# A change to a kernel

A Trainium2 kernel in Tile for eight cores. Each change is traced through the code before it is run; then its result is given, and at the end why.

## The inputs

From the reference program:

~~~python
kernel_name = 'mk_sandwich_d1_jaxref_r8_be3f50'
~~~

The reference program's inputs, by name, type and shape, before any split over the cores:

~~~text
L0_attn_x: bfloat16 [8, 1024, 128]
L0_attn_Wq: bfloat16 [512, 128]
L0_attn_Wk: bfloat16 [512, 128]
L0_attn_Wv: bfloat16 [512, 128]
L0_attn_Wo: bfloat16 [128, 512]
L0_ffn_router_prob: bfloat16 [4, 256, 4]
L0_ffn_norm_w: bfloat16 [128]
L0_ffn_norm_b: bfloat16 [128]
L0_ffn_q_w: bfloat16 [128, 128]
L0_ffn_q_b: bfloat16 [128]
L0_ffn_k_w: bfloat16 [128, 128]
L0_ffn_k_b: bfloat16 [128]
L0_ffn_v_w: bfloat16 [128, 128]
L0_ffn_v_b: bfloat16 [128]
L0_ffn_o_w: bfloat16 [128, 128]
L0_ffn_o_b: bfloat16 [128]
~~~

## The kernel

This version passes the check below.

~~~python
import numpy as np
import ml_dtypes
from concourse import mybir
import concourse.bass as bass
F32 = mybir.dt.float32
BF = mybir.dt.bfloat16
ALU = mybir.AluOpType
ACTF = mybir.ActivationFunctionType
AX = mybir.AxisListType
EPS = 1e-5
SHIFT_SLACK = 60.0 * 128.0 ** 0.5
def input_shard_spec():
    return {"L0_attn_x": (("core_a", "core_b", "hbm"), None, None)}
C_IDENT, C_PERM, C_PLACE, C_HMASK, C_TRI, C_CENTER = 0, 128, 256, 512, 516, 644
C_END = C_CENTER + 512
def _consts():
    ident = np.eye(128, dtype=np.float32)
    perm = np.zeros((128, 128), np.float32)
    for j in range(128):
        perm[j ^ 8, j] = 1.0
    place = np.zeros((2, 128, 128), np.float32)
    for g in range(2):
        for h in range(4):
            for r in range(16):
                place[g, 64 * g + 16 * h + r, 32 * h + r] = 1.0
    hmask = np.zeros((128, 4), np.float32)
    for h in range(4):
        hmask[32 * h:32 * h + 32, h] = 1.0
    tri = np.zeros((128, 2, 64), np.float32)
    for a in range(2):
        for p in range(64):
            tri[: min(128, 2 * p + a + 1), a, p] = 1.0
    center = np.zeros((128, 4, 128), np.float32)
    for e in range(4):
        m = 128 >> e
        center[:m, e, :] = -1.0 / 128.0
        center[:m, e, :m] += np.eye(m)
    mats = np.concatenate([ident, perm, place[0], place[1], hmask, tri.reshape(128, 128),
                           center.reshape(128, 512)], axis=1)
    small = np.zeros((128, 8), np.float32)
    for e in range(4):
        small[: 128 >> e, e] = 1.0
    for h in range(4):
        small[32 * h + 16, 4] = 1.0
    small[:, 5] = -0.5
    d = np.arange(128) % 32
    inv = 1.0 / 10000.0 ** (2.0 * d / 64.0)
    ang = inv[:, None] * np.arange(1024)[None, :]
    sign = np.where((np.arange(128) % 64) < 32, -1.0, 1.0)[:, None]
    cos = np.cos(ang).reshape(128, 4, 1, 256)
    sin = (np.sin(ang) * sign).reshape(128, 4, 1, 256)
    rope = np.concatenate([cos, sin], axis=2)
    bf = ml_dtypes.bfloat16
    return mats.astype(bf), small.astype(np.float32), rope.astype(bf)
class _Buf:
    def __init__(self, kind, pool, bufs, shape, dt):
        self.kind, self.pool, self.bufs, self.shape, self.dt = kind, pool, bufs, shape, dt
        self.ops, self.tile = [], None
    def alloc(self):
        self.tile = self.pool.tile(self.shape, self.dt, name=self.kind, tag=self.kind, bufs=self.bufs)
    def __getitem__(self, k):
        return self.tile[k]
class _Op:
    def __init__(self, engs, fn, ready, anchor, name):
        self.engs, self.fn, self.ready, self.anchor, self.name = engs, fn, ready, anchor, name
        self.preds, self.succs, self.bufs = {}, {}, []
        self.end = self.eng = None
UNITS = [(0, 0), (1, 0), (0, 1), (1, 1), (0, 2), (0, 3), (1, 2), (2, 0), (3, 0), (1, 3), (2, 1), (3, 1), (2, 2), (3, 2), (2, 3), (3, 3)]
ALL2 = [("2", e, g, [j]) for j in range(0, 8) for e, g in ((0, 0), (0, 1), (1, 0))]
ALL2 += [("2", 2, 0, [j, j + 1]) for j in (0, 2, 4, 6)]
ALL2 += [("2", 3, 0, [0, 1, 2, 3]), ("2", 3, 0, [4, 5, 6, 7])]
LAG, RESERVE, RATE, T0, DT = 8, 8, (4, 6, 2, 4), 9.0, 1.1
ROT = 1
GROUP = 2
LAT = {"P": 0.22, "A": 0.2, "V": 0.16, "G": 0.14, "D": 1.9}
BIAS = {"P": 0.0, "A": 0.3, "V": 0.6, "G": 0.0, "D": 0.0}
SELF = {"P": 0.0, "A": 0.06, "V": 0.07, "G": 0.07, "D": 0.0}
class _Graph:
    def __init__(self):
        self.ops, self.writer, self.readers = [], {}, {}
    def op(self, engs, fn, r=(), w=(), ready=0.0, anchor=None, name=""):
        o = _Op(engs, fn, ready, anchor, name)
        for k in list(r) + list(w):
            b = k[0] if isinstance(k, tuple) else k
            if isinstance(b, _Buf) and b not in o.bufs:
                o.bufs.append(b)
                b.ops.append(o)
        for k in r:
            if k in self.writer:
                o.preds[self.writer[k]] = 1
            self.readers.setdefault(k, {})[o] = 1
        for k in w:
            if k in self.writer:
                o.preds[self.writer[k]] = 1
            o.preds.update(self.readers.get(k, {}))
            self.writer[k] = o
            self.readers[k] = {}
        o.preds.pop(o, None)
        for p in o.preds:
            p.succs[o] = 1
        self.ops.append(o)
        return o
    def schedule(self, horizon):
        ops = self.ops
        for o in reversed(ops):
            c = min(o.engs.values())
            lst = (o.anchor if o.anchor is not None else horizon) - (0.0 if o.anchor is not None else c)
            for s in o.succs:
                lst = min(lst, s.lst - c - 0.2)
            o.lst = lst
        free = {"P": 0.0, "A": 0.0, "V": 0.0, "G": 0.0, "D": 0.0}
        allocs = {}
        todo = list(ops)
        order = []
        npred = {o: len(o.preds) for o in ops}
        avail = [o for o in ops if not npred[o]]
        ndone = 0
        while avail:
            best = {}
            for o in avail:
                slot = 0.0
                for b in o.bufs:
                    prev = allocs.setdefault(b.kind, [])
                    if b not in prev and len(prev) >= b.bufs:
                        slot = max([slot] + [99e9 if x.end is None else x.end + LAT[x.eng] for x in prev[-b.bufs].ops])
                if slot > 1e9:
                    continue
                opt = None
                for e, c in o.engs.items():
                    t = max(o.ready, slot, free[e])
                    for p in o.preds:
                        t = max(t, p.end + (SELF[e] if p.eng == e else LAT[p.eng]))
                    if opt is None or t + c + BIAS[e] < opt[0] + opt[2] + BIAS[opt[1]]:
                        opt = (t, e, c)
                best.setdefault(opt[1], []).append((opt[0], o.lst, opt[2], o))
            assert best, [o.name or hex(id(o)) for o in avail]
            pick = None
            for e, cand in best.items():
                t0 = min(x[0] for x in cand)
                x = min((x for x in cand if x[0] <= t0 + 0.1), key=lambda x: (x[1], x[0]))
                if pick is None or x[0] < pick[1][0]:
                    pick = (e, x)
            e, (t, _, c, o) = pick
            o.eng, o.start, o.end = e, t, t + c
            free[e] = o.end
            o.new = [b for b in o.bufs if b not in allocs[b.kind]]
            for b in o.new:
                allocs[b.kind].append(b)
            order.append(o)
            avail.remove(o)
            for s in o.succs:
                npred[s] -= 1
                if not npred[s]:
                    avail.append(s)
        assert len(order) == len(ops), [o.name for o in ops if o.end is None][:20]
        return order
def kernel(tc, ins, outs):
    nc = tc.nc
    out = outs[0]
    PS = bass.MemoryType.PSUM
    mats_np, small_np, rope_np = _consts()
    mats_d = nc.inline_tensor(mats_np, "k_mats")
    small_d = nc.inline_tensor(small_np, "k_small")
    rope_d = nc.inline_tensor(rope_np.reshape(128, 2048), "k_rope")
    with (
        tc.tile_pool(name="const", bufs=1) as cp,
        tc.tile_pool(name="work", bufs=2) as wp,
        tc.tile_pool(name="ps_s", bufs=2, space=PS) as ps_s,
        tc.tile_pool(name="ps_mm", bufs=2, space=PS) as ps_mm,
        tc.tile_pool(name="ps_a1", bufs=1, space=PS) as ps_a1,
        tc.tile_pool(name="ps_a2", bufs=1, space=PS) as ps_a2,
    ):
        every = [cp.tile([128, 8, 256], BF, name=f"every{e}") for e in range(4)]
        with (
            tc.collective(replica_groups=[list(range(8))], shared_outs=[t[:] for t in every], sems=4) as cc,
            tc.manual_schedule(engines={mybir.EngineType.PE, mybir.EngineType.Activation, mybir.EngineType.DVE,
                                        mybir.EngineType.Pool}),
        ):
            _program(tc, ins, out, (mats_d, small_d, rope_d), cp, wp, ps_s, ps_mm, ps_a1, ps_a2, every, cc)
def _program(tc, ins, out, consts, cp, wp, ps_s, ps_mm, ps_a1, ps_a2, every, cc):
    nc = tc.nc
    mats_d, small_d, rope_d = consts
    V, A, G, T, SP = nc.vector, nc.scalar, nc.gpsimd, nc.tensor, nc.sync
    ENG = {"A": A, "V": V, "G": G, "P": T, "D": SP}
    nosync = mybir.DependencyInfo(mybir.DependencyClass.NoSync, mybir.DependencyReason.DATA)
    graph = _Graph()
    op = graph.op
    def mm(shape, dt=F32):
        return _Buf("mm", ps_mm, 2, shape, dt)
    def wk(kind, shape, dt, bufs):
        return _Buf(kind, wp, bufs, shape, dt)
    def cA(n):
        return 0.05 + n * 0.000833
    def cV(n, rate=1, ptr=False):
        return (n / rate + (125 if ptr else 65)) / 960.0
    def cP(*ns):
        return sum(max(0.03, n / 2000.0) for n in ns)
    def copy(eng, o, i):
        if eng is A:
            A.copy(o, i)
        else:
            eng.tensor_copy(out=o, in_=i)
    def affine(eng, o, i, scale, bias):
        if eng is A:
            A.activation(o, i, ACTF.Identity, bias=bias, scale=1.0 if scale is None else scale)
        elif scale is None:
            eng.tensor_scalar(out=o, in0=i, scalar1=bias, scalar2=None, op0=ALU.add)
        else:
            eng.tensor_scalar(out=o, in0=i, scalar1=scale, scalar2=bias, op0=ALU.mult, op1=ALU.add)
    x_sb = cp.tile([128, 4, 2, 128], BF, name="x_sb")
    x_v = ins["L0_attn_x"][0].rearrange("(c p t) e -> c p (t e)", p=128, t=2)
    mats = cp.tile([128, C_END], BF, name="mats")
    w_nat = {n: cp.tile([128, 4, 128], BF, name="nat_" + n) for n in ("Wq", "Wk", "Wv")}
    def load_w(eng, n):
        eng.dma_start(out=w_nat[n][:].rearrange("p t e -> p (t e)"),
                      in_=ins["L0_attn_" + n][:, :].rearrange("(p t) e -> p (t e)", t=4))
    rope = cp.tile([128, 4, 2, 256], BF, name="rope")
    rope_dv = rope_d[:, :].rearrange("p (c k t) -> p c k t", c=4, k=2)
    wo_nat = cp.tile([128, 512], BF, name="nat_Wo")
    small = cp.tile([128, 8], F32, name="small")
    f_nat = cp.tile([128, 4, 128], BF, name="f_nat")
    cols = cp.tile([128, 5], BF, name="cols")
    SP.dma_start(out=x_sb[:, 0].rearrange("p t e -> p (t e)"), in_=x_v[0])
    A.dma_start(out=mats[:, 0:256], in_=mats_d[:, 0:256])
    G.dma_start(out=small[:], in_=small_d[:, :])
    load_w(SP, "Wq")
    load_w(A, "Wk")
    SP.dma_start(out=rope[:, 0:1], in_=rope_dv[:, 0:1])
    load_w(A, "Wv")
    SP.dma_start(out=mats[:, 256:C_END], in_=mats_d[:, 256:C_END])
    SP.dma_start(out=x_sb[:, 1].rearrange("p t e -> p (t e)"), in_=x_v[1])
    SP.dma_start(out=rope[:, 1:4], in_=rope_dv[:, 1:4])
    for c in range(2, 4):
        SP.dma_start(out=x_sb[:, c].rearrange("p t e -> p (t e)"), in_=x_v[c])
    SP.dma_start(out=wo_nat[:], in_=ins["L0_attn_Wo"][:, :])
    for i, n in enumerate(("q", "k", "v", "o")):
        SP.dma_start(out=f_nat[:, i, :], in_=ins[f"L0_ffn_{n}_w"][:, :])
    with nc.allow_non_contiguous_dma(reason="tiny bias vectors"):
        for i, n in enumerate(("norm_w", "norm_b", "q_b", "v_b", "o_b")):
            SP.dma_start(out=cols[:, i:i + 1], in_=ins["L0_ffn_" + n][:].unsqueeze(1))
    R_X = [2.5, 5.5, 7.5, 8.0]
    R_ID, R_W, R_ROPE, R_LATE = 3.0, {"Wq": 3.3, "Wk": 3.7, "Wv": 4.5}, [4.0, 7.0, 7.0, 7.0], 12.0
    ident = mats[:, C_IDENT:C_IDENT + 128]
    perm = mats[:, C_PERM:C_PERM + 128]
    place = [mats[:, C_PLACE:C_PLACE + 128], mats[:, C_PLACE + 128:C_PLACE + 256]]
    hmask = mats[:, C_HMASK:C_HMASK + 4]
    tri = mats[:, C_TRI:C_TRI + 128]
    center = mats[:, C_CENTER:C_CENTER + 512]
    expo = small[:, 5:6]
    NQ = 6
    qbd = [cp.tile([128, 2, 256], BF, name=f"qbd{k}") for k in range(NQ)]
    zeros = cp.tile([128, 512], BF, name="zeros")
    vaug = cp.tile([128, 8, 8, 65], BF, name="vaug")
    v2aug = cp.tile([128, 8, 8, 17], BF, name="v2aug")
    kT = [cp.tile([128, 1024], BF, name=f"kT{p}") for p in range(4)]
    k2T = cp.tile([128, 2, 1024], BF, name="k2T")
    negA = [cp.tile([128, 2, 128], BF, name=f"negA{i}") for i in range(2)]
    attn2 = [cp.tile([128, 2, 128], BF, name=f"attn2_{e}") for e in range(4)]
    recs = cp.tile([128, 64 + 30], F32, name="recs")
    ptl = [cp.tile([128, 2, 512], BF, name=f"ptl{i}") for i in range(3)]
    acc2 = ps_a2.tile([128, 30, 17], F32, name="acc2")
    warm = cp.tile([128, 8], F32, name="warm")
    def zero(t, pat):
        return lambda e: e.memset(t[:].rearrange(pat).bitcast(F32), 0.0)
    qix = {(c, p): (4 * p + c) % NQ for c in range(4) for p in range(4)}
    op({"V": 0.3}, zero(zeros, "p t -> p t"), w=["zeros"])
    for i in range(NQ):
        op({"V": 0.3, "G": 0.25}, zero(qbd[i], "p b t -> p (b t)"), w=[("q", i), ("qh", i)])
    op({"A": 1.4}, lambda e: A.activation(warm[:], zeros[:, 0:8], ACTF.Exp), r=["zeros"])
    op({"G": 0.3}, lambda e: G.memset(vaug[:, :, :, 64:65], 1.0), w=[("v", j) for j in range(8)])
    for i in range(3):
        op({"G": 0.3}, lambda e, i=i: G.memset(ptl[i][:, 1].rearrange("p (b t) -> p b t", b=4)[:, :, 0:64], 0.0),
           w=[("ptl", i)])
    op({"G": 0.3}, lambda e: G.memset(v2aug[:, :, :, 16:17], 1.0), w=[("v2", j) for j in range(8)])
    for i in range(2):
        op({"G": 0.14}, zero(negA[i], "p a t -> p (a t)"), w=[("negA", i)])
    for e_ in range(1, 4):
        op({"G": 0.14}, zero(attn2[e_], "p a t -> p (a t)"), w=[("attn2", e_)])
    op({"P": 0.45}, lambda e: T.matmul(acc2[:].rearrange("p a d -> p (a d)"), lhsT=zeros[:, 0:128], rhs=zeros[:, 0:510],
                                       start=True, stop=False, skip_group_check=True), r=["zeros"], w=["acc2"])
    def stats(src_key, src_fn, tag, centered=False):
        st, mv = wk("st" + tag, [128, 2, 6], F32, 2), wk("mv" + tag, [128, 2, 2], F32, 4)
        for a in range(2):
            op({"V": cV(128)}, lambda e, a=a: V.bn_stats(out=st[:, a, :], in_=src_fn(a)), r=[src_key], w=[st] if a == 0 else [(st, 1)])
        for a in range(2):
            op({"V": 0.075}, lambda e, a=a: V.bn_aggr(out=mv[:, a, :], in_=st[:, a, :]),
               r=[st, (st, 1)], w=[mv] if a == 0 else [(mv, 1)])
        return mv
    def rsqrt(src, tag, s1, s2, bufs=4):
        va, r = wk("va" + tag, [128, 2], F32, 2), wk("r" + tag, [128, 2], F32, bufs)
        if s2 is None:
            op({"V": 0.07}, lambda e: V.tensor_scalar(out=va[:], in0=src[:, :, 1], scalar1=s1, scalar2=None, op0=ALU.add),
               r=[src, (src, 1)], w=[va])
        else:
            op({"V": 0.07}, lambda e: V.tensor_scalar(out=va[:], in0=src[:, :, 1], scalar1=s1, scalar2=s2,
                                                      op0=ALU.mult, op1=ALU.add), r=[src, (src, 1)], w=[va])
        op({"G": 0.66}, lambda e: G.tensor_tensor(out=r[:], in0=va[:], in1=expo.to_broadcast([128, 2]), op=ALU.pow),
           r=[va], w=[r], ready=3.5)
        return r
    xnT = [cp.tile([128, 256], BF, name=f"xnT{c}") for c in range(4)]
    wT = {}
    def ln(c):
        xc = x_sb[:, c]
        op({"D": 0.0}, lambda e: None, w=[("x", c)], ready=R_X[c] - 2.2)
        mv = stats(("x", c), lambda a: xc[:, a, :], "x")
        r = rsqrt(mv, "x", EPS, None)
        xn = wk("xn", [128, 2, 128], BF, 2)
        for a in range(2):
            op({"V": 0.22, "G": 0.57}, lambda e, a=a: e.tensor_scalar(out=xn[:, a, :], in0=xc[:, a, :], scalar1=mv[:, a, 0:1],
                                                           scalar2=r[:, a:a + 1], op0=ALU.subtract, op1=ALU.mult),
               r=[("x", c), mv, (mv, 1), r], w=[xn] if a == 0 else [(xn, 1)])
        pt = mm([128, 2, 128], BF)
        def tr(e):
            for a in range(2):
                T.transpose(pt[:, a, :], xn[:, a, :], ident)
        op({"P": cP(128, 128)}, tr, r=[xn, (xn, 1)], w=[pt], ready=R_ID)
        op({"A": cA(256), "V": cV(256)}, lambda e: copy(e, xnT[c][:].rearrange("e (p a) -> e a p", a=2), pt[:]),
           r=[pt], w=[("xnT", c)], name=f"xnT{c}")
    def wt(name, idm, suffix):
        pt = mm([128, 4, 128], BF)
        def tr(e):
            for t in range(4):
                T.transpose(pt[:, t, :], w_nat[name][:, t, :], idm)
        op({"P": cP(128, 128, 128, 128)}, tr, w=[pt], ready=max(R_ID, R_W[name]))
        w = wT[name + suffix] = cp.tile([128, 512], BF, name="T_" + name + suffix)
        op({"A": cA(512), "V": cV(512)}, lambda e: copy(e, w[:].rearrange("e (p t) -> e t p", t=4), pt[:]), r=[pt],
           w=[("w", name + suffix)], name="w" + name + suffix)
    swapped = {}
    def swap_group(c, pg):
        qs, qw = (wk(n, [128, GROUP, 2, 256], BF, 6 // GROUP) for n in ("qs", "qw"))
        for i in range(GROUP):
            pa = mm([128, 2, 256])
            sl = slice(128 * (GROUP * pg + i), 128 * (GROUP * pg + i) + 128)
            def proj(e, pa=pa, sl=sl):
                T.matmul(pa[:, 0, :], lhsT=wT["Wq"][:, sl], rhs=xnT[c][:], start=True, stop=True)
                T.matmul(pa[:, 1, :], lhsT=wT["Wk"][:, sl], rhs=xnT[c][:], start=True, stop=True)
            op({"P": cP(256, 256)}, proj, r=[("w", "Wq"), ("w", "Wk"), ("xnT", c)], w=[pa], name=f"proj{c}{pg}")
            op({"A": cA(512), "V": cV(512)}, lambda e, pa=pa, i=i: copy(e, qs[:, i], pa[:]), r=[pa], w=[(qs, i)],
               name=f"qkev{c}{pg}")
        def swap(e):
            for i in range(4):
                SP.dma_start(out=qw[32 * i:32 * i + 32], in_=qs[32 * (i ^ 1):32 * (i ^ 1) + 32])
        op({"D": 2.2}, swap, r=[(qs, i) for i in range(GROUP)], w=[qw], name=f"swap{c}{pg}")
        return qs, qw
    def qk(c, p):
        sl = slice(128 * p, 128 * p + 128)
        ta, tb = (wk(n, [128, 2, 256], BF, 4) for n in ("ta", "tb"))
        if c < ROT:
            for k, (sfx, t) in enumerate((("", ta), ("R", tb))):
                pa = mm([128, 2, 256])
                def proj(e, pa=pa, sfx=sfx):
                    T.matmul(pa[:, 0, :], lhsT=wT["Wq" + sfx][:, sl], rhs=xnT[c][:], start=True, stop=True)
                    T.matmul(pa[:, 1, :], lhsT=wT["Wk" + sfx][:, sl], rhs=xnT[c][:], start=True, stop=True)
                op({"P": cP(256, 256)}, proj, r=[("w", "Wq" + sfx), ("w", "Wk" + sfx), ("xnT", c)], w=[pa],
                   name=f"proj{c}{p}")
                op({"V": cV(512)}, lambda e, pa=pa, t=t, k=k: V.tensor_tensor(
                    out=t[:], in0=pa[:], in1=rope[:, c, k:k + 1, :].to_broadcast([128, 2, 256]), op=ALU.mult),
                   r=[pa], w=[t], ready=R_ROPE[c], name=f"rope{c}{p}")
        else:
            if (c, p // GROUP) not in swapped:
                swapped[c, p // GROUP] = swap_group(c, p // GROUP)
            (qs, qw), i = swapped[c, p // GROUP], p % GROUP
            for k, (src, t) in enumerate(((qs, ta), (qw, tb))):
                op({"V": cV(512, 2), "G": 1.24}, lambda e, src=src, t=t, k=k: e.tensor_tensor(
                    out=t[:], in0=src[:, i], in1=rope[:, c, k:k + 1, :].to_broadcast([128, 2, 256]), op=ALU.mult),
                   r=[src, (src, i)], w=[t], ready=R_ROPE[c], name=f"rope{c}{p}")
        op({"V": cV(256, 2), "G": 0.62}, lambda e: e.tensor_tensor(
            out=kT[p][:, 256 * c:256 * c + 256], in0=ta[:, 1, :], in1=tb[:, 1, :], op=ALU.add), r=[ta, tb],
           w=[("k", c, p)])
        for b in range(2):
            rs = slice(64 * b, 64 * b + 64)
            op({"V": cV(256, 2), "G": 0.62}, lambda e, b=b, rs=rs: e.tensor_tensor(
                out=qbd[qix[c, p]][rs, b, :], in0=ta[rs, 0, :], in1=tb[rs, 0, :], op=ALU.add),
               r=[ta, tb], w=[("q", qix[c, p])] if b == 0 else [("qh", qix[c, p])])
    def vproj(c):
        for a in range(2):
            pv = mm([128, 8, 64])
            op({"P": cP(512)}, lambda e, pv=pv, a=a: T.matmul(
                pv[:].rearrange("p h d -> p (h d)"), lhsT=xnT[c][:, 128 * a:128 * a + 128], rhs=wT["Wv"][:],
                start=True, stop=True), r=[("xnT", c), ("w", "Wv")], w=[pv])
            op({"A": cA(512), "V": cV(512)}, lambda e, pv=pv, a=a: copy(e, vaug[:, 2 * c + a, :, 0:64], pv[:]),
               r=[pv], w=[("v", 2 * c + a)])
    woT = cp.tile([128, 4, 128], BF, name="woT")
    fT = cp.tile([128, 5, 128], BF, name="fT")
    owT = cp.tile([128, 4, 128], BF, name="owT")
    qbias = cp.tile([128, 2], F32, name="qbias")
    colf = cp.tile([128, 5], F32, name="colf")
    wseg = cp.tile([128, 3, 4], F32, name="wseg")
    obB = cp.tile([128, 128], BF, name="obB")
    def late():
        op({"D": 0.0}, lambda e: None, w=["late"], ready=R_LATE - 2.2)
        pt = mm([128, 4, 128])
        def f(e):
            for t in range(4):
                T.matmul(pt[:, t, :], lhsT=wo_nat[:, 128 * t:128 * t + 128], rhs=center[:, 0:128], start=True, stop=True)
        op({"P": cP(128, 128, 128, 128)}, f, r=["late"], w=[pt])
        op({"A": cA(512), "V": cV(512)}, lambda e: copy(e, woT[:], pt[:]), r=[pt], w=["woT"])
        pt2 = mm([128, 5, 128], BF)
        def f2(e):
            for g in range(2):
                T.transpose(pt2[:, g, :], f_nat[:, 0, :], place[g])
                T.transpose(pt2[:, 2 + g, :], f_nat[:, 1, :], place[g])
            T.transpose(pt2[:, 4, :], f_nat[:, 2, :], ident)
        op({"P": cP(128) * 5}, f2, r=["late"], w=[pt2])
        op({"A": cA(640), "V": cV(640)}, lambda e: copy(e, fT[:], pt2[:]), r=[pt2], w=["fT"])
        pt3 = mm([128, 512])
        op({"P": cP(512)}, lambda e: T.matmul(pt3[:], lhsT=f_nat[:, 3, :], rhs=center, start=True, stop=True),
           r=["late"], w=[pt3])
        op({"A": cA(512), "V": cV(512)}, lambda e: copy(e, owT[:].rearrange("p a d -> p (a d)"), pt3[:]), r=[pt3], w=["owT"])
        pb = mm([128, 2])
        def f4(e):
            for g in range(2):
                T.matmul(pb[:, g:g + 1], lhsT=place[g], rhs=cols[:, 2:3], start=True, stop=True)
        op({"P": 0.1}, f4, r=["late"], w=[pb])
        op({"V": 0.07}, lambda e: V.tensor_copy(out=qbias[:], in_=pb[:]), r=[pb], w=["qbias"])
        op({"V": 0.07}, lambda e: V.tensor_copy(out=colf[:], in_=cols[:]), r=["late"], w=["colf"])
        for i in range(3):
            k = (0, 1, 3)[i]
            op({"V": 0.12}, lambda e, i=i, k=k: V.tensor_scalar(out=wseg[:, i, :], in0=small[:, 0:4], scalar1=colf[:, k:k + 1],
                                                           scalar2=None, op0=ALU.mult), r=["colf"], w=[("wseg", i)])
        op({"V": 0.1, "G": 0.3}, lambda e: e.tensor_copy(out=obB[:], in_=cols[:, 4:5].to_broadcast([128, 128])),
           r=["late"], w=["obB"])
    nlast = [0]
    def step1(c, p, jj, anchor, acc):
        last = jj == 2 * c
        q = qbd[qix[c, p]][:]
        s = _Buf("s", ps_s, 2, [128, 2, 512], F32)
        keys = [("k", c_, p) for c_ in sorted({jj // 2, c})]
        def qkf(e):
            for u in range(2):
                kt = kT[p][:, 128 * (jj + u):128 * (jj + u) + 128]
                if last and u == 1:
                    T.matmul(s[:, 1, 0:256].rearrange("p (b a t) -> p b a t", b=2, a=2), lhsT=kt,
                             rhs=q[:, :, 128:256].rearrange("p b (t a) -> p b a t", a=2), start=True, stop=True)
                else:
                    T.matmul(s[:, u, :].rearrange("p (b a t) -> p b a t", b=2, a=2), lhsT=kt,
                             rhs=q.rearrange("p b (t a) -> p b a t", a=2), start=True, stop=True)
        op({"P": cP(512, 256) if last else cP(512, 512)}, qkf, r=[("q", qix[c, p]), ("qh", qix[c, p])] + keys, w=[s],
           name=f"qk{c}{p}{jj}")
        if last:
            i = nlast[0] % 3
            nlast[0] += 1
            t = ptl[i]
            hi = t[:, 1].rearrange("p (b a t) -> p b a t", b=2, a=2)[:, :, :, 64:128]
            lo = t[:, 0].rearrange("p (b a t) -> p b a t", b=2, a=2)[:, :, :, 0:64]
            op({"A": cA(512)}, lambda e: A.activation(t[:, 0], s[:, 0, :], ACTF.Exp, scale=0.125), r=[s],
               w=[("ptl", i)], anchor=anchor)
            op({"A": cA(256)}, lambda e: A.activation(
                hi, s[:, 1, 0:256].rearrange("p (b a t) -> p b a t", b=2, a=2), ACTF.Exp, scale=0.125), r=[s],
               w=[("ptlh", i)], anchor=anchor)
            mk = tri.rearrange("p (a t) -> p a t", a=2).unsqueeze(1).to_broadcast([128, 2, 2, 64])
            op({"V": cV(256, 2), "G": 0.6}, lambda e: e.tensor_tensor(out=lo, in0=lo, in1=mk, op=ALU.mult),
               w=[("ptl", i)])
            op({"V": cV(256, 2), "G": 0.6}, lambda e: e.tensor_tensor(out=hi, in0=hi, in1=mk, op=ALU.mult),
               w=[("ptlh", i)])
            rd = [("ptl", i), ("ptlh", i)]
            pt = t
        else:
            pt = wk("pt", [128, 2, 512], BF, 8)
            op({"A": cA(1024)}, lambda e: A.activation(pt[:], s[:], ACTF.Exp, scale=0.125), r=[s], w=[pt], anchor=anchor)
            rd = [pt]
        def pvf(e):
            first = None
            for u in range(2):
                j = jj + u
                for b in range(2):
                    for a in range(2):
                        o0 = 256 * b + 128 * a
                        m_ = T.matmul(acc[:, 2 * a + b, :], lhsT=pt[:, u, o0:o0 + 128], rhs=vaug[:, j, 2 * p + b, :],
                                      start=(j == 0 and a == 0 and b == 0), stop=last and u == 1, skip_group_check=True)
                        if j == 0:
                            if first is None:
                                first = m_
                            else:
                                tc.add_manual_dep(m_.ins, first.ins.name, nosync, reason="bank clear first")
        op({"P": 0.3}, pvf, r=rd + [("v", jj), ("v", jj + 1), "a1"], w=[acc], name=f"pv{c}{p}{jj}")
    def fin(c, p, acc):
        rec = recs[:, 16 * c + 4 * p:16 * c + 4 * p + 4]
        at = wk("at", [128, 4, 64], BF, 16)
        op({"V": 0.1}, lambda e: V.reciprocal(out=rec, in_=acc[:, :, 64]), r=[acc], w=[("rec", c, p)])
        op({"V": cV(256)}, lambda e: V.tensor_tensor(out=at[:], in0=acc[:, :, 0:64],
                                                     in1=rec.unsqueeze(2).to_broadcast([128, 4, 64]), op=ALU.mult),
           r=[acc, ("rec", c, p)], w=[at, "a1"])
        pt = mm([128, 2, 128], BF)
        def tr(e):
            for a in range(2):
                T.transpose(pt[:, a, :], at[:, 2 * a:2 * a + 2, :].rearrange("p b d -> p (b d)"), ident)
        op({"P": cP(128, 128)}, tr, r=[at], w=[pt])
        aT = wk(f"aT{p}", [128, 2, 128], BF, 4)
        op({"A": cA(256), "V": cV(256, 2)}, lambda e: copy(e, aT[:], pt[:]), r=[pt], w=[aT])
        return aT
    x1k, tck = {}, {}
    k0bd = cp.tile([128, 2, 4, 64], BF, name="k0bd")
    q2bd = {}
    def post(c, aTs):
        po = mm([128, 2, 128])
        def f(e):
            for a in range(2):
                for p in range(4):
                    T.matmul(po[:, a, :], lhsT=aTs[p][:, a, :], rhs=woT[:, p, :], start=(p == 0), stop=(p == 3))
        op({"P": cP(128) * 8}, f, r=aTs + ["woT"], w=[po], name=f"oproj{c}")
        mv = stats(po, lambda a: po[:, a, :], "o")
        r = rsqrt(mv, "o", EPS, None)
        x1 = x1k[c] = cp.tile([128, 2, 128], F32, name=f"x1_{c}")
        for a in range(2):
            op({"V": 0.263}, lambda e, a=a: V.scalar_tensor_tensor(
                out=x1[:, a, :], in0=po[:, a, :], scalar=r[:, a:a + 1], in1=x_sb[:, c, a, :], op0=ALU.mult, op1=ALU.add),
               r=[po, r, ("x", c)], w=[("x1", c, a)])
        op({"V": 0.0}, lambda e: None, r=[("x1", c, 0), ("x1", c, 1)], w=[("x1", c)])
        mt = stats(("x1", c), lambda a: x1[:, a, :], "t")
        rz = rsqrt(mt, "z", 1.0 + EPS, EPS * EPS)
        z = wk("z", [128, 2, 128], BF, 2)
        for a in range(2):
            op({"V": 0.256}, lambda e, a=a: e.tensor_scalar(out=z[:, a, :], in0=x1[:, a, :], scalar1=mt[:, a, 0:1],
                                                            scalar2=rz[:, a:a + 1], op0=ALU.subtract, op1=ALU.mult),
               r=[("x1", c), mt, (mt, 1), rz], w=[z] if a == 0 else [(z, 1)])
        pz = mm([128, 2, 128], BF)
        def tr(e):
            for a in range(2):
                T.transpose(pz[:, a, :], z[:, a, :], ident)
        op({"P": cP(128, 128)}, tr, r=[z, (z, 1)], w=[pz])
        zT = wk("zT", [128, 256], BF, 4)
        op({"A": cA(256), "V": cV(256, 1, True)}, lambda e: affine(
            e, zT[:], pz[:].rearrange("p a t -> p (a t)"), wseg[:, 0, c:c + 1], wseg[:, 1, c:c + 1]),
           r=[pz, ("wseg", 0), ("wseg", 1)], w=[zT], name=f"zT{c}")
        rt = rsqrt(mt, "t", EPS, None)
        tc_ = tck[c] = cp.tile([128, 2, 128], F32, name=f"tc{c}")
        for a in range(2):
            op({"V": 0.256, "G": 0.57}, lambda e, a=a: e.tensor_scalar(
                out=tc_[:, a, :], in0=x1[:, a, :], scalar1=mt[:, a, 0:1], scalar2=rt[:, a:a + 1], op0=ALU.subtract,
                op1=ALU.mult), r=[("x1", c), mt, (mt, 1), rt], w=[("tc", c, a)])
        nh = 8 >> c
        hh = min(nh, 4)
        pk = mm([128, 2, 256])
        def kf(e):
            for g in range(2):
                T.matmul(pk[:, g, :], lhsT=fT[:, 2 + g, :], rhs=zT[:], start=True, stop=True)
        op({"P": cP(256, 256)}, kf, r=[zT, "fT"], w=[pk])
        op({"A": cA(512), "V": cV(512, 1, True)}, lambda e: affine(
            e, k2T[:, :, 256 * c:256 * c + 256], pk[:], None, small[:, 4:5]), r=[pk], w=[("k2", c)])
        pv = mm([128, 2, 8, 16])
        def vf(e):
            for a in range(2):
                T.matmul(pv[:, a].rearrange("p h d -> p (h d)"), lhsT=zT[:, 128 * a:128 * a + 128], rhs=fT[:, 4, :],
                         start=True, stop=True)
        op({"P": cP(128, 128)}, vf, r=[zT, "fT"], w=[pv])
        op({"A": cA(256), "V": cV(256)}, lambda e: copy(e, v2aug[:, 2 * c:2 * c + 2, :, 0:16], pv[:]),
           r=[pv], w=[("v2", 2 * c), ("v2", 2 * c + 1)])
        if c == 0:
            for g in range(2):
                op({"G": 0.6}, lambda e, g=g: G.tensor_tensor(
                    out=k0bd[:, g], in0=k2T[:, g, 0:64].unsqueeze(1).to_broadcast([128, 4, 64]),
                    in1=hmask.unsqueeze(2).to_broadcast([128, 4, 64]), op=ALU.mult), r=[("k2", 0)], w=[("k0bd", g)])
        for g in range((nh + 3) // 4):
            pq, qp = mm([128, 256]), wk("qp", [128, 256], BF, 5)
            op({"P": cP(256)}, lambda e, pq=pq, g=g: T.matmul(pq[:], lhsT=fT[:, g, :], rhs=zT[:], start=True, stop=True),
               r=[zT, "fT"], w=[pq])
            op({"A": cA(256), "V": cV(256, 1, True)}, lambda e, pq=pq, qp=qp, g=g: affine(
                e, qp[:], pq[:], None, qbias[:, g:g + 1]), r=[pq, "qbias"], w=[qp])
            mx = wk("mx", [128, 2, 4], F32, 5)
            s0 = mm([128, 2, 4, 64])
            def s0f(e, s0=s0, qp=qp, g=g):
                for a in range(2):
                    T.matmul(s0[:, a, 0:hh, :].rearrange("p h k -> p (h k)"), lhsT=qp[:, 128 * a:128 * a + 128],
                             rhs=k0bd[:, g, 0:hh, :].rearrange("p h k -> p (h k)"), start=True, stop=True)
            op({"P": cP(64 * hh, 64 * hh)}, s0f, r=[qp, ("k0bd", g)], w=[s0])
            op({"V": cV(128 * hh)}, lambda e, s0=s0, mx=mx: V.tensor_reduce(
                out=mx[:, :, 0:hh], in_=s0[:, :, 0:hh, :], axis=AX.X, op=ALU.max), r=[s0], w=[mx])
            na = negA[g]
            op({"V": 0.07}, lambda e, mx=mx, na=na: V.tensor_scalar(
                out=na[:].rearrange("p a (h r) -> p a h r", h=4)[:, :, 0:hh, 16], in0=mx[:, :, 0:hh],
                scalar1=-1.0, scalar2=-SHIFT_SLACK, op0=ALU.mult, op1=ALU.add), r=[mx], w=[("negA", g)])
            pq2 = mm([128, 256])
            def qf(e, pq2=pq2, g=g, na=na):
                T.matmul(pq2[:], lhsT=fT[:, g, :], rhs=zT[:], start=True, stop=False, skip_group_check=True)
                for a in range(2):
                    T.matmul(pq2[:, 128 * a:128 * a + 128], lhsT=na[:, a, :], rhs=ident, start=False, stop=(a == 1),
                             skip_group_check=True)
            op({"P": cP(256, 128, 128)}, qf, r=[zT, "fT", ("negA", g)], w=[pq2])
            qb = q2bd[c, g] = cp.tile([128, hh, 256], BF, name=f"q2bd{c}_{g}")
            op({"V": cV(256 * hh, 1, True)}, lambda e, pq2=pq2, qb=qb, g=g: V.scalar_tensor_tensor(
                out=qb[:], in0=pq2[:].unsqueeze(1).to_broadcast([128, hh, 256]), scalar=qbias[:, g:g + 1],
                in1=hmask[:, 0:hh].unsqueeze(2).to_broadcast([128, hh, 256]), op0=ALU.add, op1=ALU.mult),
               r=[pq2, "qbias"], w=[("q2", c, g)], name=f"q2bd{c}{g}")
    abase = [0, 16, 24, 28]
    def step2(e_, g, js, anchor):
        nh = 8 >> e_
        hh = min(nh, 4)
        w = hh * 256
        tot = w * len(js)
        s = _Buf("s", ps_s, 2, [128, 2, 512], F32)
        pt = wk("pt", [128, 2, 512], BF, 8)
        def qkf(e):
            qv = q2bd[e_, g][:].rearrange("p h t -> p (h t)")
            sv = s[:].rearrange("p u t -> p (u t)")
            for i, j in enumerate(js):
                for n0 in range(0, w, 512):
                    n1 = min(n0 + 512, w)
                    T.matmul(sv[:, i * w + n0:i * w + n1], lhsT=k2T[:, g, 128 * j:128 * j + 128], rhs=qv[:, n0:n1],
                             start=True, stop=True, skip_group_check=True)
        op({"P": tot / 2000.0}, qkf, r=[("q2", e_, g)] + [("k2", j // 2) for j in js[::2]], w=[s])
        op({"A": cA(tot)}, lambda e: A.activation(pt[:].rearrange("p u t -> p (u t)")[:, 0:tot],
                                                  s[:].rearrange("p u t -> p (u t)")[:, 0:tot], ACTF.Exp,
                                                  scale=128.0 ** -0.5), r=[s], w=[pt], anchor=anchor)
        def pvf(e):
            pv = pt[:].rearrange("p u t -> p (u t)")
            for i, j in enumerate(js):
                for h in range(hh):
                    for a in range(2):
                        o0 = i * w + 256 * h + 128 * a
                        T.matmul(acc2[:, abase[e_] + a * nh + 4 * g + h, :], lhsT=pv[:, o0:o0 + 128],
                                 rhs=v2aug[:, j, 4 * g + h, :], start=False, stop=(j == 7), skip_group_check=True)
        op({"P": 0.026 * tot / 128}, pvf, r=[pt, "acc2"] + [("v2", j) for j in js] + [("acc2", e_)])
    out_v = out[:, :, :].rearrange("r (c p a) e -> c p r (a e)", p=128, a=2)
    stg = [cp.tile([128, 256], BF, name=f"stg{e}") for e in range(4)]
    def seg(e_):
        nh = 8 >> e_
        n = 2 * nh
        ac = acc2[:, abase[e_]:abase[e_] + n, :]
        rec = recs[:, 64 + abase[e_]:64 + abase[e_] + n]
        op({"V": 0.1}, lambda e: V.reciprocal(out=rec, in_=ac[:, :, 16]), r=["acc2"], w=[("acc2", e_)])
        op({"V": cV(16 * n)}, lambda e: V.tensor_tensor(
            out=attn2[e_][:, :, 0:16 * nh].rearrange("p a (h d) -> p a h d", h=nh),
            in0=ac[:, :, 0:16].rearrange("p (a h) d -> p a h d", a=2),
            in1=rec.rearrange("p (a h) -> p a h", a=2).unsqueeze(3).to_broadcast([128, 2, nh, 16]), op=ALU.mult),
           r=[("acc2", e_)], w=[("attn2", e_)])
        pt, aT = mm([128, 2, 128], BF), wk("a2T", [128, 2, 128], BF, 2)
        def tr(e):
            for a in range(2):
                T.transpose(pt[:, a, :], attn2[e_][:, a, :], ident)
        op({"P": cP(128, 128)}, tr, r=[("attn2", e_)], w=[pt])
        op({"A": cA(256), "V": cV(256, 1, True)}, lambda e: affine(e, aT[:], pt[:], None, wseg[:, 2, e_:e_ + 1]),
           r=[pt, ("wseg", 2)], w=[aT])
        po = mm([128, 2, 128])
        def of(e):
            for a in range(2):
                T.matmul(po[:, a, :], lhsT=obB[:], rhs=center[:, 128 * e_:128 * e_ + 128], start=True, stop=False)
                T.matmul(po[:, a, :], lhsT=aT[:, a, :], rhs=owT[:, e_, :], start=False, stop=True)
        op({"P": cP(128) * 4}, of, r=[aT, "obB", "owT"], w=[po])
        gt = wk("gt", [128, 2, 128], F32, 2)
        op({"V": cV(256)}, lambda e: V.tensor_tensor(out=gt[:], in0=po[:], in1=tck[e_][:], op=ALU.add),
           r=[po, ("tc", e_, 0), ("tc", e_, 1)], w=[gt])
        mv = stats(gt, lambda a: gt[:, a, :], "g")
        r = rsqrt(mv, "g", EPS, None)
        for a in range(2):
            op({"V": 0.263}, lambda e, a=a: V.scalar_tensor_tensor(
                out=stg[e_][:, 128 * a:128 * a + 128], in0=gt[:, a, :], scalar=r[:, a:a + 1], in1=x1k[e_][:, a, :],
                op0=ALU.mult, op1=ALU.add), r=[gt, r, ("x1", e_)], w=[("stg", e_, a)])
        op({"G": 0.1}, lambda e: cc.remote_dma_broadcast_einops(
            every[e_][:], stg[e_][:], remote_sem=cc.sems[e_], repeat="R p f -> S p R f"),
           r=[("stg", e_, 0), ("stg", e_, 1)], w=["bc", ("every", e_)])
        def fin_(e):
            cc.wait_inc(cc.sems[e_], 16, acquire=[every[e_][:]])
            SP.dma_start(out=out_v[e_], in_=every[e_][:])
        op({"D": 3.0}, fin_, r=[("every", e_)])
    ln(0)
    wt("Wq", ident, "")
    wt("Wk", ident, "")
    wt("Wq", perm, "R")
    wt("Wk", perm, "R")
    plan, queue, wait = [], [], []
    for i, (c, p) in enumerate(UNITS):
        for jj in range(0, 2 * c + 2, 2):
            plan.append(("1", c, p, jj))
            for k in list(wait):
                wait.remove(k)
                if k[0] > 1:
                    wait.append((k[0] - 1, k[1]))
                else:
                    d = k[1]
                    queue += [q for q in ALL2 if max(q[1], q[3][-1] // 2) == d]
            if RATE[c] and len(plan) % RATE[c] == 0 and len(queue) > RESERVE:
                plan.append(queue.pop(0))
        if all((c, p_) in UNITS[:i + 1] for p_ in range(4)):
            wait.append((LAG, c))
    rest = [q for q in ALL2 if q not in plan]
    rest.sort(key=lambda q: (max(q[1], q[3][-1] // 2) == 3, q[1]))
    plan += rest
    when, t = {}, T0
    for q in plan:
        when[repr(q)] = t
        t += DT
    aTs = {}
    seen = set()
    def stage2(c):
        post(c, [aTs[c, p] for p in range(4)])
        for q in plan:
            if q[0] == "2" and max(q[1], q[3][-1] // 2) == c:
                step2(q[1], q[2], q[3], when[repr(q)])
    for c, p in UNITS:
        if c and c not in seen:
            ln(c)
        qk(c, p)
        if not seen:
            wt("Wv", ident, "")
        if c not in seen:
            vproj(c)
        seen.add(c)
        acc = _Buf("a1", ps_a1, 1, [128, 4, 65], F32)
        for jj in range(0, 2 * c + 2, 2):
            step1(c, p, jj, when[repr(("1", c, p, jj))], acc)
        aTs[c, p] = fin(c, p, acc)
        if (c, p) == UNITS[2]:
            late()
        if all((c, p_) in aTs for p_ in range(4)):
            stage2(c)
    for e_ in range(4):
        seg(e_)
    for o in graph.schedule(t + 12.0):
        for b in o.new:
            b.alloc()
        o.fn(ENG[o.eng])
~~~

## The check

Each version is built for the chip and then run in the instruction-level simulator with its race detector on. The run must end, and the outputs must be finite and agree with the reference within bounds. A version can fail by a data race, a semaphore race, a deadlock, NaN or inf, wrong values, a read of memory that it has not written, or a refusal by the build. The simulator fills memory that was never written with NaN and refuses most reads of bytes that still belong to an earlier tile. Tile gives a tile its slot at its first write; tiles of one tag take their slots in the order in which the code first writes them, while other ready work may be reordered; a deadlock over slots is found when the kernel is built.

## Change 1, to the kernel above

~~~diff
--- before.py
+++ after.py
@@ -2,6 +2,7 @@
 import ml_dtypes
 from concourse import mybir
 import concourse.bass as bass
+from concourse.replica_groups import get_cc_xor_peer_info
 F32 = mybir.dt.float32
 BF = mybir.dt.bfloat16
 ALU = mybir.AluOpType
@@ -646,13 +647,22 @@
             op({"V": 0.263}, lambda e, a=a: V.scalar_tensor_tensor(
                 out=stg[e_][:, 128 * a:128 * a + 128], in0=gt[:, a, :], scalar=r[:, a:a + 1], in1=x1k[e_][:, a, :],
                 op0=ALU.mult, op1=ALU.add), r=[gt, r, ("x1", e_)], w=[("stg", e_, a)])
-        op({"G": 0.1}, lambda e: cc.remote_dma_broadcast_einops(
-            every[e_][:], stg[e_][:], remote_sem=cc.sems[e_], repeat="R p f -> S p R f"),
-           r=[("stg", e_, 0), ("stg", e_, 1)], w=["bc", ("every", e_)])
-        def fin_(e):
-            cc.wait_inc(cc.sems[e_], 16, acquire=[every[e_][:]])
-            SP.dma_start(out=out_v[e_], in_=every[e_][:])
-        op({"D": 3.0}, fin_, r=[("every", e_)])
+        def send(e):
+            for arm in tc.SwitchCoreId([mybir.EngineType.Pool], n=512):
+                r = arm.logical % 8
+                to = get_cc_xor_peer_info(arm.logical, r, node_id_4=arm.node_id_4) if r else None
+                cc.remote_dma(
+                    every[e_][:, r, :], stg[e_][:], remote_sem=cc.sems[e_],
+                    pid=to.peer_pid if r else arm.pa.pnc, routing_id=to.peer_routing_id if r else arm.pa.rid,
+                    dma_engine_mask=to.peer_dma_mask if r else 0xFFFF)
+                if r == 0:
+                    total = 16
+                    for q in range(1, 8):
+                        mask = get_cc_xor_peer_info(arm.logical + q, q, node_id_4=arm.node_id_4).peer_dma_mask
+                        total += bin(mask).count("1")
+                    cc.wait_inc(cc.sems[e_], total, acquire=[every[e_][:]])
+        op({"G": 0.1}, send, r=[("stg", e_, 0), ("stg", e_, 1)], w=["bc", ("every", e_)])
+        op({"D": 3.0}, lambda e: SP.dma_start(out=out_v[e_], in_=every[e_][:]), r=[("every", e_)])
     ln(0)
     wt("Wq", ident, "")
     wt("Wk", ident, "")
~~~

### Trace

1. The hunks, in order.
 - Import hunk: adds `get_cc_xor_peer_info` from `concourse.replica_groups`. No buffer changes.
 - `seg` hunk, send side: `cc.remote_dma_broadcast_einops(every[e_][:], stg[e_][:], ...)` becomes `send`, a `tc.SwitchCoreId` on Pool with n=512. Each arm makes one `cc.remote_dma` into `every[e_][:, r, :]` with `remote_sem=cc.sems[e_]`.
 - `seg` hunk, wait side: `cc.wait_inc(cc.sems[e_], 16, acquire=[every[e_][:]])` leaves `fin_` and reappears inside `if r == 0`, with the count `total`.
 - `seg` hunk, store: `SP.dma_start(out=out_v[e_], in_=every[e_][:])` stays, now alone in the "D" op and outside any arm.

2. Sizes. `every[e]` is [128, 8, 256] bf16, 4096 B per partition, four of them, unchanged. `stg[e]` is [128, 256] bf16. `every[e_][:, r, :]` is [128, 256], the same shape and dtype as the source. For r = 0, 3, 7 the byte ranges per partition are 0..511, 1536..2047 and 3584..4095. The slices are disjoint and r stays below 8, so the eight senders cannot overwrite one another. No pool tag or PSUM bank is touched.

3. Who receives? The arm computes `r = arm.logical % 8` and asks `get_cc_xor_peer_info(arm.logical, r, ...)`. By the name, the peer is the rank XOR r.
 - Rank 0: `r` is 0, `to` is None, and the target is `arm.pa.pnc` / `arm.pa.rid`, the core itself.
 - Rank 1: 1 ^ 1 = 0.
 - Rank 5: 5 ^ 5 = 0.
 - Rank 7: 7 ^ 7 = 0.
 Every core therefore sends its block to rank 0, and nobody sends to ranks 1 to 7. The old call had `repeat="R p f -> S p R f"`, which gave every destination S all eight blocks R. The broadcast has become a gather onto one core.

4. Does the count on rank 0 match the increments? The self-send uses `dma_engine_mask` 0xFFFF, which has 16 bits, and `total = 16` starts there. For q = 1..7 the loop adds the set bits of `get_cc_xor_peer_info(arm.logical + q, q, ...).peer_dma_mask`. With `arm.logical` a multiple of 8, `arm.logical + q` is the sender of rank q, asked with the same q that the sender uses. So the receiver counts the mask that the sender passes. The old constant 16 belonged to the broadcast, 8 senders together giving 16. The new total is larger because each send uses its own mask. Whether each set bit gives exactly one increment is inside `cc.remote_dma`, whose lines are left out. The Trainium skill's DMA page does say that each participating engine posts +1 after its own data, and that an intermediate value does not show which bytes have landed. Here the wait is for the full sum of all senders, so no early increment can stand in for a missing one.

5. Can different segments meet one wait? `cc.sems[e_]` differs for e_ = 0, 1, 2, 3, and each is sent to and waited on once per core. The wait is traced in each arm with `arm.logical` 0, 8, ..., 504, but a core executes only one arm. Nothing printed shows a counter carried between arms. No semaphore race follows from the printed lines.

6. Does rank 0 deadlock? Its Pool issues its own send before the wait. Ranks 1 to 7 issue theirs with no wait after it. Pool on rank 0 is held during segment e_ until all cores have sent segment e_, and no sender needs anything from rank 0's later work. For e_ = 0 the senders move on, and for e_ = 3 the same holds. No cycle is formed. Later Pool work on rank 0, such as the pow of the next `rsqrt`, may be delayed but not blocked for ever.

7. Is `stg[e_]` complete before the send? The "G" op reads `("stg", e_, 0)` and `("stg", e_, 1)`, written by the two Vector ops, and each `stg[e_]` is its own tile in the bufs=1 pool. The source is not reused. This closes.

8. Is the store on rank 0 ordered after the arrivals? `acquire=[every[e_][:]]` names the whole tile on Pool, and the SP store reads that tile. The store's graph op also reads `("every", e_)`, which `send` writes, so it is traced later. All eight slices have landed when the wait is met. Rank 0's output is sound.

9. What does the store read on ranks 1 to 7? The line is `op({"D": 3.0}, lambda e: SP.dma_start(out=out_v[e_], in_=every[e_][:]), r=[("every", e_)])`, with no test on r. Writers of `every[e_]` in the whole kernel: the tile is created in `kernel`, listed in `shared_outs`, and written only through `cc.remote_dma`. No memset touches it; the zeroing ops cover `zeros`, `qbd`, `negA`, `attn2` and `ptl` parts. For rank 3, its own send goes to rank 0's `every[e_][:, 3, :]`, not to its local tile. By step 3 no other rank targets it.
 So for e_ = 0 on rank 3 all 128 x 8 x 256 elements are unwritten, and the same holds for e_ = 1, 2, 3 and for every rank from 1 to 7.

10. Could those bytes belong to an earlier tile, giving a refusal instead? `every` comes from `cp`, the bufs=1 constant pool, with a separate name for each e, and is opened before everything else. No earlier tile held that slot in the printed code. The bytes are never-written memory, which the simulator fills with NaN. The DMA copies NaN into `out_v[e_]` on seven cores, so the whole output there is NaN.

11. Does that reach the check? Each core owns an output `outs[0]` with the full `r` axis, and the passing version filled it identically on all eight. The check demands finite outputs. If only rank 0's output were compared and the NaN copied elsewhere were ignored, the gather would be enough; the lines that choose the cores compared are left out. This is the remaining route to a pass.

12. Build side. The new names `SwitchCoreId`, `arm.pa`, `peer_routing_id` and `peer_dma_mask` have no printed definition. The send sits on Pool, as before, with SBUF operands at both ends, and no compute operand is new. Nothing printed points to a refusal.

13. Weighing. Slices, counts, ordering and progress on rank 0 hold. The certain fact on every schedule is the unconditional store of `every[e_]` on ranks 1 to 7, where nothing writes it. The unwritten fill there is NaN and goes straight to an output, so the expected failure is a non-finite output. A report naming the unwritten read itself is the near alternative, and a check confined to rank 0 would let the version through.

Verdict before the run: it produces NaN or inf (chance of passing: 36 in 100).

### Result

The version read memory that it had not written, or went out of bounds.

~~~text
concourse.bass_interp.WorkerFailure: Worker process crashed during simulation: 2 (exit code 1)
Worker 2 raised RuntimeError: Attempt to read data for sbuf tensor every0_112 (id: 6) accessed memory that's uninitialized
~~~

## Trying a fix

Steps 3 and 9 found this: worker 2, a rank other than 0, reads `every0_112`, its `every[0]`, with no sender. Every rank's store needs all eight slices and its own count. Sending to each XOR peer supplies them; guarding the store would leave seven ranks' outputs unwritten.

~~~diff
--- before.py
+++ after.py
@@ -651,15 +651,15 @@
             for arm in tc.SwitchCoreId([mybir.EngineType.Pool], n=512):
                 r = arm.logical % 8
-                to = get_cc_xor_peer_info(arm.logical, r, node_id_4=arm.node_id_4) if r else None
-                cc.remote_dma(
-                    every[e_][:, r, :], stg[e_][:], remote_sem=cc.sems[e_],
-                    pid=to.peer_pid if r else arm.pa.pnc, routing_id=to.peer_routing_id if r else arm.pa.rid,
-                    dma_engine_mask=to.peer_dma_mask if r else 0xFFFF)
-                if r == 0:
-                    total = 16
-                    for q in range(1, 8):
-                        mask = get_cc_xor_peer_info(arm.logical + q, q, node_id_4=arm.node_id_4).peer_dma_mask
+                total = 16
+                for q in range(8):
+                    to = get_cc_xor_peer_info(arm.logical, q, node_id_4=arm.node_id_4) if q else None
+                    cc.remote_dma(
+                        every[e_][:, r, :], stg[e_][:], remote_sem=cc.sems[e_],
+                        pid=to.peer_pid if q else arm.pa.pnc, routing_id=to.peer_routing_id if q else arm.pa.rid,
+                        dma_engine_mask=to.peer_dma_mask if q else 0xFFFF)
+                    if q:
+                        mask = get_cc_xor_peer_info(arm.logical ^ q, q, node_id_4=arm.node_id_4).peer_dma_mask
                         total += bin(mask).count("1")
-                    cc.wait_inc(cc.sems[e_], total, acquire=[every[e_][:]])
+                cc.wait_inc(cc.sems[e_], total, acquire=[every[e_][:]])
         op({"G": 0.1}, send, r=[("stg", e_, 0), ("stg", e_, 1)], w=["bc", ("every", e_)])
         op({"D": 3.0}, lambda e: SP.dma_start(out=out_v[e_], in_=every[e_][:]), r=[("every", e_)])
~~~

Each rank now pushes its slice to itself and to seven peers, so every rank receives slices 0 to 7, and its total sums the masks of the senders `arm.logical ^ q`. The store then reads only arrived bytes. The risks are eight sends in each of 512 arms, four times over, which may be too much for the build, and a mask whose set bits do not equal the increments. Neither is visible in the printed lines, so a pass is only moderately likely. Chance of passing: 56 in 100.

The patched version passed the check.

The patched version passed, so eight sends per arm fit the build and the summed masks matched the arrivals. The run does not show which ranks' outputs are compared, and the version was not run on a chip. The patch cures the fault: every rank's `every[e_]` is filled and its count covers all senders. It gives up the gather onto rank 0, with one send per core, and keeps the XOR-addressed `cc.remote_dma`.

## Why change 1 failed

A dependent placed after the join waits for the largest count announced in any arm, and the join pads the arms that announced less, a settled point of the tools. So the store does not hang on ranks 1 to 7, and the padding brings no data. Before the change the broadcast filled `every[e_]` on all eight cores for the same store.

On a chip (not run) ranks 1 to 7 would store stale bytes to their own outputs. Whether anything uses those outputs is not printed, so harm is unclear.

The trace in hindsight. Step 9 decided it and holds: `every[e_]` has no writer on ranks 1 to 7. The form of the failure was predicted wrongly.

Step 10, "The DMA copies NaN into `out_v[e_]`", and step 13, "the expected failure is a non-finite output", are false: the simulator refused the read first. Step 13 did name that as the near alternative.

Step 6, "Pool on rank 0 is held during segment e_", is false: `cc.wait_inc` executes nothing by default and holds no engine; later accesses to the acquired buffer wait.

Step 5, "each is sent to and waited on once per core", is false: only the arms with `r == 0` announce a count, and nothing is sent to ranks 1 to 7.

Steps 3 and 4 rested on unprinted helpers. Step 11, "the gather would be enough", and step 13, "a check confined to rank 0 would let the version through", are false for this version: the read itself fails, whichever outputs are compared.

To carry over. When a broadcast to all cores is replaced by sends to one core, check that every later read of the destination is confined to that core, or that something else writes the tile on the cores where it is read; a store after the join still runs on the others, and here nothing has written the tile there.
